# A change to a kernel

A Trainium2 kernel in raw Bass. Each change is traced through the code before it is run; then its result is given, and at the end why.

## The inputs

From the reference program:

~~~python
kernel_name = 'mk_adj_resnorm_d1_adj_r2_7becdf'
_drawn_inputs = setup_inputs
def setup_inputs(seed: int=0):
    np.random.seed(seed)
    _w = jnp.asarray
    def _rec_inputs():
        import jax
        import jax.numpy as jnp
        _gk = jax.random.key(seed)
        x = -0.0002928 + 1 * jax.random.normal(jax.random.fold_in(_gk, 1), (64, 128, 256), jnp.float32)
        _a = jax.random.bernoulli(jax.random.fold_in(_gk, 2), 0.125, (64, 128, 128))
        _a = jnp.logical_or(_a, jnp.swapaxes(_a, -1, -2))
        _a = jnp.logical_or(_a, jnp.eye(128, dtype=bool))
        adj = _a.astype(jnp.int32)
        return (x, adj)
    x, adj = _rec_inputs()
    def _L0_gnn_setup():
        import jax, jax.numpy as jnp
        import numpy as np
        L = 3
        D = 256
        B, N = (8, 512)
        EPS = 1e-05
        def layernorm(x, gamma, beta):
            mu = jnp.mean(x, axis=-1, keepdims=True)
            var = jnp.var(x, axis=-1, keepdims=True)
            return (x - mu) * jax.lax.rsqrt(var + EPS) * gamma + beta
        key = jax.random.key(seed)
        ks = jax.random.split(key, 12)
        s = 1.0 / np.sqrt(D)
        node_features = jax.random.normal(ks[0], (B, N, D), dtype=jnp.float32)
        adjacency_matrix = jax.random.randint(ks[1], (B, N, N), 0, 2, dtype=jnp.int32)
        return {'node_features': node_features, 'adjacency_matrix': adjacency_matrix, 'attn_w': jax.random.normal(ks[2], (L, 2 * D), dtype=jnp.float32) * (1.0 / np.sqrt(2 * D)), 'attn_b': jax.random.normal(ks[3], (L,), dtype=jnp.float32) * 0.01, 'W1': jax.random.normal(ks[4], (L, D, 4 * D), dtype=jnp.float32) * s, 'b1': jnp.zeros((L, 4 * D), dtype=jnp.float32), 'W2': jax.random.normal(ks[5], (L, 4 * D, D), dtype=jnp.float32) * (1.0 / np.sqrt(4 * D)), 'b2': jnp.zeros((L, D), dtype=jnp.float32), 'g1': jnp.ones((L, D), dtype=jnp.float32), 'beta1': jnp.zeros((L, D), dtype=jnp.float32), 'g2': jnp.ones((L, D), dtype=jnp.float32), 'beta2': jnp.zeros((L, D), dtype=jnp.float32)}
    _L0_gnn_all = _L0_gnn_setup()
    _L0_gnn_in = {k: v for k, v in _L0_gnn_all.items() if k in ('attn_w', 'attn_b', 'W1', 'b1', 'W2', 'b2', 'g1', 'beta1', 'g2', 'beta2')}
    del _L0_gnn_all
    return {'x': x, 'adj': adj, 'L0_gnn_attn_w': _L0_gnn_in['attn_w'], 'L0_gnn_attn_b': _L0_gnn_in['attn_b'], 'L0_gnn_W1': _L0_gnn_in['W1'], 'L0_gnn_b1': _L0_gnn_in['b1'], 'L0_gnn_W2': _L0_gnn_in['W2'], 'L0_gnn_b2': _L0_gnn_in['b2'], 'L0_gnn_g1': _L0_gnn_in['g1'], 'L0_gnn_beta1': _L0_gnn_in['beta1'], 'L0_gnn_g2': _L0_gnn_in['g2'], 'L0_gnn_beta2': _L0_gnn_in['beta2']}
def setup_inputs(seed=0):
    import zlib
    import numpy as np
    out = dict(_drawn_inputs(seed))
    spreads = {'L0_gnn_b1': (0.0, 0.1),
     'L0_gnn_b2': (0.0, 0.1),
     'L0_gnn_g1': (1.0, 0.2),
     'L0_gnn_beta1': (0.0, 0.1),
     'L0_gnn_g2': (1.0, 0.2),
     'L0_gnn_beta2': (0.0, 0.1)}
    factors = {'L0_gnn_attn_b': 64.0}
    for name, (base, spread) in spreads.items():
        noise = np.random.default_rng([zlib.crc32(name.encode()), seed]).standard_normal(out[name].shape)
        drawn = base * np.exp(spread * noise) if base else spread * noise
        out[name] = jnp.asarray(drawn.astype(out[name].dtype))
    for name, factor in factors.items():
        out[name] = (out[name] * factor).astype(out[name].dtype)
    return out
~~~

## The kernel

This version passes the check below. Parts that the changes do not touch are left out, as marked.

~~~python
from contextlib import ExitStack
import concourse.bass as bass
from concourse import mybir
ALU = mybir.AluOpType
ACT = mybir.ActivationFunctionType
F32 = mybir.dt.float32
F32R = mybir.dt.float32r
I32 = mybir.dt.int32
AX_X = mybir.AxisListType.X
P = 128
EPS = 1e-5
MASKED = 1e30
SLOPE = 0.2
def gnn_layers_resnorm_kernel(nc, x, adj, attn_w, attn_b, W1, b1, W2, b2, g1, beta1, g2, beta2, out):
    B, N, D = x.shape
    L, _, F = W1.shape
    G = 4
    NG = B // G
    U = L * NG
    KD = D // P
    KF = F // P
    T = G * N
    GD = G * D
    assert N == P and T == 512 and NG == 16 and KD == 2 and KF == 8
    with ExitStack() as ctx:
        def sb(name, shape, dt=F32):
            return ctx.enter_context(nc.sbuf_tensor(name, shape, dt))
        def psum(name, shape):
            return ctx.enter_context(nc.psum_tensor(name, shape, F32))
        def sem(name):
            return ctx.enter_context(nc.semaphore(name))
        X = sb("X", [P, B * D])
        w1_raw = sb("w1_raw", [P, KD, F])
        w2_raw = sb("w2_raw", [P, KF, D])
        w1_hi = sb("w1_hi", [P, KD, F], F32R)
        w1_lo = sb("w1_lo", [P, KD, F], F32R)
# ... lines 37 to 45 left out
        g1_cols = sb("g1_cols", [P, L, KD])
        beta1_cols = sb("beta1_cols", [P, L, KD])
        b1_cols = sb("b1_cols", [P, L, KF])
        ident = sb("ident", [P, P])
        neg_ident = sb("neg_ident", [P, P])
        neg_ident_r = sb("neg_ident_r", [P, P], F32R)
        minus_half = sb("minus_half", [P, G])
# ... lines 53 to 72 left out
        scratch1 = sb("scratch1", [P, 4, G])
        z1 = sb("z1", [P, GD])
        q = sb("q", [P, GD])
        ht = sb("ht", [P, KD, T])
        ht_hi = sb("ht_hi", [P, KD, T], F32R)
        ht_lo = sb("ht_lo", [P, KD, T], F32R)
        act_out = sb("act_out", [P, 2, T])
        act_hi = sb("act_hi", [P, KF, T], F32R)
        act_lo = sb("act_lo", [P, KF, T], F32R)
        res2 = sb("res2", [P, GD])
        stats2 = sb("stats2", [P, G, 6])
        moments2 = sb("moments2", [P, G, 2])
# ... lines 85 to 87 left out
        moments3 = sb("moments3", [P, G, 2])
        scratch3 = sb("scratch3", [P, 4, G])
        ps_mix = psum("ps_mix", [P, 2, T])
        ps_mlp = psum("ps_mlp", [P, 2, T])
        ps_hid = [psum("ps_hid0", [P, T]), psum("ps_hid1", [P, T])]
        ps_scores = psum("ps_scores", [P, T])
        ps_pt = psum("ps_pt", [P, T])
        params_in = sem("params_in")
        x_in = sem("x_in")
        adj_landed = sem("adj_landed")
        w1_in = sem("w1_in")
# ... lines 99 to 104 left out
        w1_split = sem("w1_split")
        w1_hi_done = sem("w1_hi_done")
        w2_split = sem("w2_split")
        w2_hi_done = sem("w2_hi_done")
        c1_done = sem("c1_done")
        dots_done = sem("dots_done")
        sj_hi_done = sem("sj_hi_done")
        sj_done = sem("sj_done")
        neg_si_done = sem("neg_si_done")
# ... lines 114 to 131 left out
        z1_done = sem("z1_done")
        q_step = sem("q_step")
        zt_mm = sem("zt_mm")
        ht_done = sem("ht_done")
        ht_hi_done = sem("ht_hi_done")
        ht_lo_done = sem("ht_lo_done")
        hid_mm = sem("hid_mm")
        gelu_done = sem("gelu_done")
        act_hi_done = sem("act_hi_done")
        act_lo_done = sem("act_lo_done")
        mlp_mm = sem("mlp_mm")
        res2_done = sem("res2_done")
        stats2_done = sem("stats2_done")
        moments2_done = sem("moments2_done")
        norm2_step = sem("norm2_step")
# ... lines 147 to 151 left out
        moments3_done = sem("moments3_done")
        norm3_step = sem("norm3_step")
        y_done = sem("y_done")
        held = sem("held")
        LAST = (L - 1) * NG
        N_PARAMS = 8 + 2 * KD + L
        def group(u):
            return u % NG
        def layer(u):
            return u // NG
        def xg(u):
            return X[:, bass.ds(group(u) * GD, GD)]
# ... lines 164 to 169 left out
        def col(params, u, c):
            return params[:, bass.ds(layer(u), 1), c]
        def by_graph(ap):
            return ap.rearrange("p (b d) -> p b d", b=G)
        def need(eng, semaphore, value):
            if not isinstance(value, int) or value > 0:
                eng.wait_ge(semaphore, value)
        def hold(eng, semaphore, value):
            need(eng, semaphore, value)
            if not isinstance(value, int):
                eng.sem_inc(held, 1)
        def run_steps(eng, start, step, swap_weights=None, enter_layer=None):
            start()
            step(0, close=None)
            with eng.Fori(0, L - 1) as l:
                if enter_layer is not None:
                    enter_layer(l + 1)
                with eng.Fori(1, NG) as g:
                    step(l * NG + g, close="x")
                if swap_weights is not None:
                    swap_weights(l + 1)
                step(l * NG + NG, close="x")
            with eng.Fori(LAST + 1, U - 3) as t:
                step(t, close="y")
            step(U - 3, close="y", dots=False)
            step(U - 2, close="y", dots=False, scores=False)
            step(U - 1, close="y", dots=False, scores=False, mix=False)
            step(U, close="y", dots=False, scores=False, mix=False, mlp=False)
        ctx.enter_context(nc.allow_non_contiguous_dma(reason="3072 small parameters go down the partitions, once"))
        block = ctx.enter_context(nc.Block())
        @block.sync
        def _(sp):
            def param(dst, src):
                sp.dma_start(dst, src).then_inc(params_in, 16)
            def rows_of(src):
                return src.rearrange("(o l) d -> o l d", o=1).broadcast_to([P, L, src.shape[1]])
            def load_x(g):
                sp.dma_start(by_graph(X[:, bass.ds(g * GD, GD)]),
                             x[bass.ds(g * G, G), :, :].rearrange("b i d -> i b d")).then_inc(x_in, 16)
            def load_adj(u):
                need(sp, blocked_done, u)
                sp.dma_start(by_graph(adj_in[:, :]),
                             adj[bass.ds(group(u) * G, G), :, :].rearrange("b i j -> i b j")
                             ).then_inc(adj_landed, 16)
                hold(sp, adj_landed, 16 * u + 16)
            def load_weights(l):
                need(sp, w1_split, l)
                sp.dma_start(w1_raw[:, :, :], W1[bass.ds(l, 1), :, :].rearrange("o (k p) f -> p (o k) f", p=P)
                             ).then_inc(w1_in, 16)
                need(sp, w2_split, l)
                sp.dma_start(w2_raw[:, :, :], W2[bass.ds(l, 1), :, :].rearrange("o (k p) d -> p (o k) d", p=P)
                             ).then_inc(w2_in, 16)
            def start():
# ... lines 223 to 237 left out
                load_weights(0)
                sp.wait_ge(x_in, 16)
                load_x(1)
                load_adj(1)
                sp.wait_ge(x_in, 32)
                with sp.Fori(2, NG) as g:
                    load_x(g)
                    hold(sp, x_in, 16 * g + 16)
            def step(t, close, dots=True, scores=True, mix=True, mlp=True):
                if close == "y":
                    n = t - 1 - LAST
                    need(sp, stored, 16 * n)
                    sp.dma_start(by_graph(y[:, :]),
                                 x[bass.ds(group(t - 1) * G, G), :, :].rearrange("b i d -> i b d")
                                 ).then_inc(x_first_in, 16)
                if scores:
                    load_adj(t + 2)
                if close == "y":
                    sp.wait_ge(y_done, G * n + G)
                    sp.dma_start(out[bass.ds(group(t - 1) * G, G), :, :].rearrange("b i d -> i b d"),
                                 by_graph(y[:, :])).then_inc(stored, 16)
            run_steps(sp, start, step, enter_layer=load_weights)
            sp.wait_ge(stored, 16 * NG)
        @block.gpsimd
        def _(pool):
            def offsets(u):
                pool.wait_ge(blocked_done, u + 1)
                hold(pool, neg_si_done, u + 1)
                for b in range(G):
                    pool.tensor_scalar(offset[:, b * N:(b + 1) * N], offset[:, b * N:(b + 1) * N], MASKED,
                                       neg_si[:, b:b + 1], ALU.mult, ALU.add).then_inc(offset_done, 1)
            def normalise(n, first, moments_done, moments, scratch, norm_step, src, dst, dst_done):
                var, rstd, nmean, shift = (scratch[:, i, :] for i in range(4))
                pool.wait_ge(moments_done, G * n + G + first)
                hold(pool, dst_done, G * n + first)
                pool.tensor_scalar(var, moments[:, :, 1], EPS, None, ALU.add).then_inc(norm_step, 1)
                pool.tensor_scalar(nmean, moments[:, :, 0], -1.0, None, ALU.mult).then_inc(norm_step, 1)
                pool.wait_ge(norm_step, 4 * n + 2 + first)
                pool.tensor_tensor(rstd, var, minus_half[:, :], ALU.pow).then_inc(norm_step, 1)
                pool.wait_ge(norm_step, 4 * n + 3 + first)
                pool.tensor_tensor(shift, nmean, rstd, ALU.mult).then_inc(norm_step, 1)
                hold(pool, norm_step, 4 * n + 4 + first)
                for b in range(G):
                    pool.tensor_scalar(dst[:, b * D:(b + 1) * D], src[:, b * D:(b + 1) * D], rstd[:, b:b + 1],
                                       shift[:, b:b + 1], ALU.mult, ALU.add).then_inc(dst_done, 1)
            def normalise1(u):
                need(pool, zt_mm, KD * u)
                need(pool, q_step, 2 * u)
                normalise(u, 0, moments1_done, moments1, scratch1, norm1_step, res1, z1, z1_done)
            def residual1(u):
                pool.wait_ge(z1_done, G * u + G)
                pool.wait_ge(c1_done, 1)
                hold(pool, res2_done, 2 * u)
                pool.tensor_tensor(by_graph(q[:, :]), by_graph(z1[:, :]), rows4(g1_rows, u), ALU.mult
                                   ).then_inc(q_step, 1)
                hold(pool, q_step, 2 * u + 1)
                pool.tensor_tensor(by_graph(q[:, :]), by_graph(q[:, :]), rows4(c1_rows, u), ALU.add
                                   ).then_inc(q_step, 1)
# ... lines 296 to 305 left out
            def start():
                for tile in (ident, neg_ident):
                    pool.memset(tile[:, :], 0.0).then_inc(ident_done, 1)
                pool.memset(minus_half[:, :], -0.5).then_inc(norm_const, 1)
                for i, free in enumerate((z2_done, x_scaled, x_done)):
                    pool.memset(res2[:, i:i + 1], 0.0).then_inc(free, 1)
                pool.memset(scratch2[:, 0, 0:1], 0.0).then_inc(norm2_step, 1)
                pool.wait_ge(ident_done, 2)
                for tile, fill in ((ident, 1.0), (neg_ident, -1.0)):
                    pool.affine_select(out=tile[:, :], in_=tile[:, :], compare_op=ALU.not_equal, fill=fill, base=0,
                                       pattern=[[-1, P]], channel_multiplier=1).then_inc(ident_done, 1)
                pool.wait_ge(params_in, 16 * N_PARAMS)
                pool.tensor_tensor(c1_rows[:, :, :], c1_rows[:, :, :], y[:, 0:L * D].rearrange("p (l d) -> p l d", l=L), ALU.add
                                   ).then_inc(c1_done, 1)
                pool.wait_ge(norm_const, 1)
                offsets(0)
                normalise1(0)
                offsets(1)
            def step(t, close, dots=True, scores=True, mix=True, mlp=True):
                if mlp:
                    residual1(t)
                if close:
                    normalise2(t - 1)
                if mix:
                    normalise1(t + 1)
                if scores:
                    offsets(t + 2)
                if close:
                    update_x(t - 1)
                if close == "y":
                    n = t - 1 - LAST
                    normalise(n, 0, moments3_done, moments3, scratch3, norm3_step, y, y, y_done)
            run_steps(pool, start, step)
        @block.scalar
        def _(act):
            def split_weights(l):
                act.wait_ge(w1_in, 16 * l + 16)
                need(act, hid_mm, l * (NG * KF))
                act.activation(w1_hi[:, :, :], w1_raw[:, :, :], ACT.Copy).then_inc(w1_hi_done, 1)
                act.wait_ge(w2_in, 16 * l + 16)
                need(act, mlp_mm, l * (NG * 2))
                act.activation(w2_hi[:, :, :], w2_raw[:, :, :], ACT.Copy).then_inc(w2_hi_done, 1)
            def x_high(u):
                need(act, mix_mm, 2 * u)
                need(act, x_lo_done, u)
                act.activation(x_hi[:, :], xg(u), ACT.Copy).then_inc(x_hi_done, 1)
            def softmax_numerators(u):
                act.wait_ge(neg_max_done, u + 1)
                need(act, pt_mm, u)
                need(act, row_inv_done, u)
                for b in range(G):
                    act.activation(prob[:, b * N:(b + 1) * N], neg_scores[:, b * N:(b + 1) * N], ACT.Exp,
                                   bias=neg_max[:, b:b + 1], scale=-1.0, accum_out=row_sum[:, b:b + 1]
                                   ).then_inc(prob_done, 1)
            def pt_high(u):
                act.wait_ge(pt_mm, u + 1)
                need(act, mix_mm, 2 * u)
                need(act, pt_done, u)
                act.activation(pt_hi[:, :], ps_pt[:, :], ACT.Copy).then_inc(pt_hi_done, 1)
            def h_transposed(u):
                for k in range(KD):
                    act.wait_ge(zt_mm, KD * u + k + 1)
                    if k == 0:
                        need(act, ht_lo_done, u)
                        need(act, hid_mm, KF * u)
                    for dst, done in ((ht, ht_done), (ht_hi, ht_hi_done)):
                        act.activation(dst[:, k, :], ps_mix[:, k, :], ACT.Identity, bias=col(beta1_cols, u, k),
                                       scale=col(g1_cols, u, k)).then_inc(done, 1)
            def gelu(u, c):
                act.wait_ge(hid_mm, KF * u + c + 1)
                need(act, act_lo_done, KF * u + c - 1)
                act.activation(act_out[:, c % 2, :], ps_hid[c % 2][:, :], ACT.Gelu, bias=col(b1_cols, u, c)
                               ).then_inc(gelu_done, 1)
                act.wait_ge(gelu_done, KF * u + c + 1)
                if c == 0:
                    need(act, mlp_mm, 2 * u)
                act.activation(act_hi[:, c, :], act_out[:, c % 2, :], ACT.Copy).then_inc(act_hi_done, 1)
            def start():
                act.wait_ge(x_in, 16)
                x_high(0)
                act.wait_ge(params_in, 16 * N_PARAMS)
                softmax_numerators(0)
                pt_high(0)
                split_weights(0)
                h_transposed(0)
                act.wait_ge(x_in, 32)
                x_high(1)
                softmax_numerators(1)
                pt_high(1)
            def step(t, close, dots=True, scores=True, mix=True, mlp=True):
                if mlp:
                    for c in range(KF):
                        gelu(t, c)
                if scores:
                    x_high(t + 2)
                    softmax_numerators(t + 2)
                if mix:
                    h_transposed(t + 1)
                if scores:
                    pt_high(t + 2)
            run_steps(act, start, step, swap_weights=split_weights)
        @block.vector
        def _(dve):
            def split_weights(l):
                dve.wait_ge(w1_hi_done, l + 1)
                need(dve, hid_mm, l * (NG * KF))
                dve.tensor_tensor(w1_lo[:, :, :], w1_raw[:, :, :], w1_hi[:, :, :].bitcast(F32), ALU.subtract
                                  ).then_inc(w1_split, 1)
                dve.wait_ge(w2_hi_done, l + 1)
                need(dve, mlp_mm, l * (NG * 2))
                dve.tensor_tensor(w2_lo[:, :, :], w2_raw[:, :, :], w2_hi[:, :, :].bitcast(F32), ALU.subtract
                                  ).then_inc(w2_split, 1)
            def token_dots(u):
                dve.wait_ge(x_in, 16 * group(u) + 16)
                need(dve, neg_si_done, u)
                need(dve, sj_done, u)
                for n in range(2 * G):
                    b = n % G
                    sign, weights, dot = (-1.0, wi_rows, si_raw) if n < G else (1.0, wj_rows, sj)
                    need(dve, dots_done, 2 * G * u + n - 1)
                    dve.scalar_tensor_tensor(dot_junk[:, n % 2, :], xb(u, b), sign, row(weights, u), ALU.mult,
                                             ALU.mult, accum_out=dot[:, b:b + 1]).then_inc(dots_done, 1)
                dve.wait_ge(dots_done, 2 * G * u + G)
                need(dve, offset_done, G * u)
                dve.tensor_scalar(neg_si[:, :], si_raw[:, :], bias_attn[:, bass.ds(layer(u), 1)], None, ALU.subtract
                                  ).then_inc(neg_si_done, 1)
                dve.wait_ge(dots_done, 2 * G * u + 2 * G)
                need(dve, scores_mm, u)
                dve.tensor_copy(sj_hi[:, :], sj[:, :]).then_inc(sj_hi_done, 1)
                dve.wait_ge(sj_hi_done, u + 1)
                dve.tensor_tensor(sj_lo[:, :], sj[:, :], sj_hi[:, :].bitcast(F32), ALU.subtract).then_inc(sj_done, 1)
            def compare(u):
                dve.wait_ge(adj_landed, 16 * u + 16)
                need(dve, neg_scores_done, u)
                dve.tensor_tensor(by_graph(offset[:, :]), by_graph(adj_in[:, :]),
                                  neg_ident[:, :].unsqueeze(1).broadcast_to([P, G, N]), ALU.is_le
                                  ).then_inc(blocked_done, 1)
# ... lines 443 to 464 left out
            def add_mix(u):
                dve.wait_ge(row_inv_done, u + 1)
                need(dve, z1_done, G * u)
                for b in range(G):
                    if b % 2 == 0:
                        dve.wait_ge(mix_mm, 2 * u + b // 2 + 1)
                    dve.scalar_tensor_tensor(res1[:, b * D:(b + 1) * D], ps_mix[:, b // 2, (b % 2) * D:(b % 2 + 1) * D],
                                             row_inv[:, b:b + 1], xb(u, b), ALU.mult, ALU.add).then_inc(res1_done, 1)
            def statistics(n, first, src, src_done, per_src, stats, stats_done, moments, moments_done, norm_step):
                need(dve, moments_done, G * n + first)
                for b in range(G):
                    if b % (G // per_src) == 0:
                        dve.wait_ge(src_done, per_src * n + b // (G // per_src) + 1)
                    dve.bn_stats(stats[:, b, :], src[:, b * D:(b + 1) * D]).then_inc(stats_done, 1)
                need(dve, norm_step, 4 * n + first)
                hold(dve, stats_done, G * n + G)
                for b in range(G):
                    dve.bn_aggr(moments[:, b, :], stats[:, b, :]).then_inc(moments_done, 1)
            def statistics1(u):
                statistics(u, 0, res1, res1_done, G, stats1, stats1_done, moments1, moments1_done, norm1_step)
            def h_low(u):
                dve.wait_ge(ht_hi_done, KD * u + KD)
                dve.wait_ge(ht_done, KD * u + KD)
                need(dve, hid_mm, KF * u)
                dve.tensor_tensor(ht_lo[:, :, :], ht[:, :, :], ht_hi[:, :, :].bitcast(F32), ALU.subtract
                                  ).then_inc(ht_lo_done, 1)
            def act_low(u, c):
                dve.wait_ge(act_hi_done, KF * u + c + 1)
                if c == 0:
                    need(dve, mlp_mm, 2 * u)
                dve.tensor_tensor(act_lo[:, c, :], act_out[:, c % 2, :], act_hi[:, c, :].bitcast(F32), ALU.subtract
                                  ).then_inc(act_lo_done, 1)
            def add_mlp(u):
                dve.wait_ge(q_step, 2 * u + 2)
                dve.wait_ge(z2_done, G * u + 1)
                dve.wait_ge(x_scaled, u + 1)
                for i in range(2):
                    dve.wait_ge(mlp_mm, 2 * u + i + 1)
                    dve.tensor_tensor(res2[:, i * T:(i + 1) * T], ps_mlp[:, i, :], q[:, i * T:(i + 1) * T], ALU.add
                                      ).then_inc(res2_done, 1)
            def add_input(u):
                n = u - LAST
                dve.wait_ge(x_done, u + 2)
                dve.wait_ge(x_first_in, 16 * n + 16)
                dve.tensor_tensor(y[:, :], xg(u), y[:, :], ALU.add).then_inc(res3_done, 1)
                statistics(n, 0, y, res3_done, 1, stats3, stats3_done, moments3, moments3_done, norm3_step)
# ... lines 511 to 515 left out
            def start():
                dve.memset(moments2[:, :, :], 0.0).then_inc(moments2_done, 1)
                dve.wait_ge(ident_done, 4)
                dve.tensor_copy(neg_ident_r[:, :], neg_ident[:, :]).then_inc(neg_ident_done, 1)
                dve.wait_ge(params_in, 16 * N_PARAMS)
                token_dots(0)
                compare(0)
                scores_to_mix(0)
                split_weights(0)
                add_mix(0)
                statistics1(0)
                h_low(0)
                token_dots(1)
                compare(1)
                scores_to_mix(1)
                token_dots(2)
            def step(t, close, dots=True, scores=True, mix=True, mlp=True):
                def low(c):
                    if mlp:
                        act_low(t, c)
                if close:
                    add_mlp(t - 1)
                low(0)
                if close:
                    statistics(t - 1, 1, res2, res2_done, 2, stats2, stats2_done, moments2, moments2_done, norm2_step)
                low(1)
                low(2)
                if mix:
                    add_mix(t + 1)
                low(3)
                if mix:
                    statistics1(t + 1)
                low(4)
                if scores:
                    compare(t + 2)
                low(5)
                low(6)
                low(7)
                if scores:
                    masked_scores(t + 2)
                    x_low(t + 2)
                if close == "y":
                    add_input(t - 1)
                if mix:
                    h_low(t + 1)
                if scores:
                    invert_sums(t + 2)
                if dots:
                    token_dots(t + 3)
                if scores:
                    pt_low(t + 2)
            run_steps(dve, start, step, swap_weights=split_weights)
        @block.tensor
        def _(pe):
            def split_product(dst, products, done=None):
                last = None
                for n, (stationary, moving) in enumerate(products):
                    last = pe.matmul(dst, stationary, moving, start=(n == 0), stop=(n == len(products) - 1))
                if done is not None:
                    last.then_inc(done, 1)
            def spread_scores(u):
                pe.wait_ge(sj_done, u + 1)
                need(pe, neg_scores_done, u)
                for b in range(G):
                    split_product(ps_scores[:, b * N:(b + 1) * N],
                                  [(half[:, b:b + 1].broadcast_to([P, N]), neg_ident_r[:, :]) for half in (sj_hi, sj_lo)],
                                  scores_mm if b == G - 1 else None)
            def transpose_probs(u):
                pe.wait_ge(prob_done, G * u + G)
                need(pe, pt_done, u)
                for b in range(G):
                    last = pe.transpose(ps_pt[:, b * N:(b + 1) * N], prob[:, b * N:(b + 1) * N], ident[:, :])
                last.then_inc(pt_mm, 1)
            def mix_neighbours(u):
                pe.wait_ge(pt_done, u + 1)
                pe.wait_ge(x_lo_done, u + 1)
                need(pe, ht_hi_done, KD * u)
                need(pe, ht_done, KD * u)
                for b in range(G):
                    tok, feat = slice(b * N, (b + 1) * N), slice(b * D, (b + 1) * D)
                    split_product(ps_mix[:, b // 2, (b % 2) * D:(b % 2 + 1) * D],
                                  [(pt_hi[:, tok], x_hi[:, feat]), (pt_hi[:, tok], x_lo[:, feat]),
                                   (pt_lo[:, tok], x_hi[:, feat])],
                                  mix_mm if b % 2 else None)
            def transpose_z(u):
                pe.wait_ge(z1_done, G * u + G)
                pe.wait_ge(res1_done, G * u + G)
                for k in range(KD):
                    for b in range(G):
                        last = pe.transpose(ps_mix[:, k, b * N:(b + 1) * N], z1[:, b * D + k * P:b * D + (k + 1) * P],
                                            ident[:, :])
                    last.then_inc(zt_mm, 1)
            def first_product(u, c):
                if c == 0:
                    pe.wait_ge(ht_lo_done, u + 1)
                    pe.wait_ge(w1_split, layer(u) + 1)
                need(pe, gelu_done, KF * u + c - 1)
                cols = slice(c * P, (c + 1) * P)
                split_product(ps_hid[c % 2][:, :],
                              [(w[:, k, cols], h[:, k, :]) for w, h in ((w1_hi, ht_hi), (w1_lo, ht_hi), (w1_hi, ht_lo))
                               for k in range(KD)], hid_mm)
            def second_product(u, b):
                tok = slice(b * N, (b + 1) * N)
                dst = ps_mlp[:, b // 2, (b % 2) * D:(b % 2 + 1) * D]
                if b == 0:
                    pe.wait_ge(w2_split, layer(u) + 1)
                    need(pe, res2_done, 2 * u)
                for c in range(KF):
                    if b == 0:
                        pe.wait_ge(act_hi_done, KF * u + c + 1)
                    pe.matmul(dst, act_hi[:, c, tok], w2_hi[:, c, :], start=(c == 0), stop=False)
                    pe.matmul(dst, act_hi[:, c, tok], w2_lo[:, c, :], start=False, stop=False)
                for c in range(KF):
                    if b == 0:
                        pe.wait_ge(act_lo_done, KF * u + c + 1)
                    last = pe.matmul(dst, act_lo[:, c, tok], w2_hi[:, c, :], start=False, stop=(c == KF - 1))
                if b % 2:
                    last.then_inc(mlp_mm, 1)
            def start():
                pe.wait_ge(ident_done, 4)
                pe.wait_ge(neg_ident_done, 1)
                spread_scores(0)
                transpose_probs(0)
                mix_neighbours(0)
                transpose_z(0)
                spread_scores(1)
                transpose_probs(1)
            def step(t, close, dots=True, scores=True, mix=True, mlp=True):
                if mlp:
                    first_product(t, 0)
                    first_product(t, 1)
# ... lines 647 to 661 left out
                    transpose_probs(t + 2)
                if mlp:
                    second_product(t, 3)
            run_steps(pe, start, step)
_INS = ['x', 'adj', 'L0_gnn_attn_w', 'L0_gnn_attn_b', 'L0_gnn_W1', 'L0_gnn_b1', 'L0_gnn_W2', 'L0_gnn_b2',
        'L0_gnn_g1', 'L0_gnn_beta1', 'L0_gnn_g2', 'L0_gnn_beta2']
_OUTS = [((64, 128, 256), 'float32')]
def kernel(**inputs):
# ... lines 670 to 675 left out
    for name in _INS:
        a = _np.ascontiguousarray(inputs[name])
        arrays[f"in_{name}_dram"] = a
        args.append(nc.dram_tensor(f"in_{name}_dram", a.shape, _mybir.dt.from_np(a.dtype), kind="ExternalInput").ap())
    for i, (shape, dtype) in enumerate(_OUTS):
        dt = _mybir.dt.from_np(_np.dtype(dtype))
        args.append(nc.dram_tensor(f"out_{i}_dram", shape, dt, kind="ExternalOutput").ap())
# ... lines 683 to 687 left out
~~~

## The check

Each version is built for the chip and then run in the instruction-level simulator with its race detector on. The run must end, and the outputs must be finite and agree with the reference within bounds. A version can fail by a data race, a semaphore race, a deadlock, NaN or inf, wrong values, a read of memory that it has not written, or a refusal by the build. The simulator fills memory that was never written with NaN and refuses most reads of bytes that still belong to an earlier tile. The race detector takes semaphore waits and drains, with what follows from them, as order. Queue order serves between TensorE's matmuls and transposes, except in the row-tile case below; on another engine it does not order a compute instruction's write after an earlier compute instruction's read, whatever the distance. It also counts as data races, when nothing orders them, two engines on one PSUM bank and 32-partition quadrant, reads included; two matmuls from different row tiles of one tiling mode into one bank and quadrant; and two Pool instructions in which different Q7 cores both read or both write the same 16 partitions, the cores being counted from each operand's start partition. A wait on an engine's compute instruction covers its earlier compute instructions. Most reads of SBUF or PSUM bytes last written under another tensor's name are refused, padding included.

## Change 1, to the kernel above

~~~diff
--- before.py
+++ after.py
@@ -11,7 +11,7 @@
 EPS = 1e-5
 MASKED = 1e30
 SLOPE = 0.2
-def gnn_layers_resnorm_kernel(nc, x, adj, attn_w, attn_b, W1, b1, W2, b2, g1, beta1, g2, beta2, out):
+def gnn_layers_resnorm_kernel(nc, x, adj, attn_w, attn_b, W1, b1, W2, b2, g1, beta1, g2, beta2, y_dram):
     B, N, D = x.shape
     L, _, F = W1.shape
     G = 4
@@ -46,6 +46,8 @@
         g1_cols = sb("g1_cols", [P, L, KD])
         beta1_cols = sb("beta1_cols", [P, L, KD])
         b1_cols = sb("b1_cols", [P, L, KF])
+        b1_now = sb("b1_now", [P, KF])
+        table_junk = sb("table_junk", [P, 1])
         ident = sb("ident", [P, P])
         neg_ident = sb("neg_ident", [P, P])
         neg_ident_r = sb("neg_ident_r", [P, P], F32R)
@@ -73,10 +75,9 @@
         scratch1 = sb("scratch1", [P, 4, G])
         z1 = sb("z1", [P, GD])
         q = sb("q", [P, GD])
-        ht = sb("ht", [P, KD, T])
-        ht_hi = sb("ht_hi", [P, KD, T], F32R)
-        ht_lo = sb("ht_lo", [P, KD, T], F32R)
-        act_out = sb("act_out", [P, 2, T])
+        zt_hi = sb("zt_hi", [P, KD, T], F32R)
+        zt_lo = sb("zt_lo", [P, KD, T], F32R)
+        act_out = sb("act_out", [P, 4, T])
         act_hi = sb("act_hi", [P, KF, T], F32R)
         act_lo = sb("act_lo", [P, KF, T], F32R)
         res2 = sb("res2", [P, GD])
@@ -107,6 +108,8 @@
         w2_split = sem("w2_split")
         w2_hi_done = sem("w2_hi_done")
         c1_done = sem("c1_done")
+        bias_mm = sem("bias_mm")
+        b1_done = sem("b1_done")
         dots_done = sem("dots_done")
         sj_hi_done = sem("sj_hi_done")
         sj_done = sem("sj_done")
@@ -132,9 +135,8 @@
         z1_done = sem("z1_done")
         q_step = sem("q_step")
         zt_mm = sem("zt_mm")
-        ht_done = sem("ht_done")
-        ht_hi_done = sem("ht_hi_done")
-        ht_lo_done = sem("ht_lo_done")
+        zt_hi_done = sem("zt_hi_done")
+        zt_lo_done = sem("zt_lo_done")
         hid_mm = sem("hid_mm")
         gelu_done = sem("gelu_done")
         act_hi_done = sem("act_hi_done")
@@ -180,21 +182,23 @@
                 eng.sem_inc(held, 1)
         def run_steps(eng, start, step, swap_weights=None, enter_layer=None):
             start()
-            step(0, close=None)
+            step(0, close=False)
             with eng.Fori(0, L - 1) as l:
                 if enter_layer is not None:
                     enter_layer(l + 1)
                 with eng.Fori(1, NG) as g:
-                    step(l * NG + g, close="x")
+                    step(l * NG + g)
                 if swap_weights is not None:
                     swap_weights(l + 1)
-                step(l * NG + NG, close="x")
-            with eng.Fori(LAST + 1, U - 3) as t:
-                step(t, close="y")
-            step(U - 3, close="y", dots=False)
-            step(U - 2, close="y", dots=False, scores=False)
-            step(U - 1, close="y", dots=False, scores=False, mix=False)
-            step(U, close="y", dots=False, scores=False, mix=False, mlp=False)
+                step(l * NG + NG)
+            step(LAST + 1)
+            with eng.Fori(LAST + 2, U - 3) as t:
+                step(t, out=True)
+            step(U - 3, out=True, dots=False)
+            step(U - 2, out=True, dots=False, scores=False)
+            step(U - 1, out=True, dots=False, scores=False, mix=False)
+            step(U, out=True, dots=False, scores=False, mix=False, mlp=False)
+            step(U + 1, out=True, dots=False, scores=False, mix=False, mlp=False, close=False)
         ctx.enter_context(nc.allow_non_contiguous_dma(reason="3072 small parameters go down the partitions, once"))
         block = ctx.enter_context(nc.Block())
         @block.sync
@@ -213,7 +217,8 @@
                              ).then_inc(adj_landed, 16)
                 hold(sp, adj_landed, 16 * u + 16)
             def load_weights(l):
-                need(sp, w1_split, l)
+                need(sp, w1_split, KD * l)
+                need(sp, bias_mm, l)
                 sp.dma_start(w1_raw[:, :, :], W1[bass.ds(l, 1), :, :].rearrange("o (k p) f -> p (o k) f", p=P)
                              ).then_inc(w1_in, 16)
                 need(sp, w2_split, l)
@@ -243,18 +248,18 @@
                 with sp.Fori(2, NG) as g:
                     load_x(g)
                     hold(sp, x_in, 16 * g + 16)
-            def step(t, close, dots=True, scores=True, mix=True, mlp=True):
-                if close == "y":
-                    n = t - 1 - LAST
+            def step(t, dots=True, scores=True, mix=True, mlp=True, close=True, out=False):
+                if out:
+                    n = t - 2 - LAST
                     need(sp, stored, 16 * n)
                     sp.dma_start(by_graph(y[:, :]),
-                                 x[bass.ds(group(t - 1) * G, G), :, :].rearrange("b i d -> i b d")
+                                 x[bass.ds(group(t - 2) * G, G), :, :].rearrange("b i d -> i b d")
                                  ).then_inc(x_first_in, 16)
                 if scores:
                     load_adj(t + 2)
-                if close == "y":
+                if out:
                     sp.wait_ge(y_done, G * n + G)
-                    sp.dma_start(out[bass.ds(group(t - 1) * G, G), :, :].rearrange("b i d -> i b d"),
+                    sp.dma_start(y_dram[bass.ds(group(t - 2) * G, G), :, :].rearrange("b i d -> i b d"),
                                  by_graph(y[:, :])).then_inc(stored, 16)
             run_steps(sp, start, step, enter_layer=load_weights)
             sp.wait_ge(stored, 16 * NG)
@@ -266,7 +271,7 @@
                 for b in range(G):
                     pool.tensor_scalar(offset[:, b * N:(b + 1) * N], offset[:, b * N:(b + 1) * N], MASKED,
                                        neg_si[:, b:b + 1], ALU.mult, ALU.add).then_inc(offset_done, 1)
-            def normalise(n, first, moments_done, moments, scratch, norm_step, src, dst, dst_done):
+            def scale_and_shift(n, first, moments_done, moments, scratch, norm_step, dst_done):
                 var, rstd, nmean, shift = (scratch[:, i, :] for i in range(4))
                 pool.wait_ge(moments_done, G * n + G + first)
                 hold(pool, dst_done, G * n + first)
@@ -276,12 +281,15 @@
                 pool.tensor_tensor(rstd, var, minus_half[:, :], ALU.pow).then_inc(norm_step, 1)
                 pool.wait_ge(norm_step, 4 * n + 3 + first)
                 pool.tensor_tensor(shift, nmean, rstd, ALU.mult).then_inc(norm_step, 1)
+            def normalise(n, first, moments_done, moments, scratch, norm_step, src, dst, dst_done):
+                scale_and_shift(n, first, moments_done, moments, scratch, norm_step, dst_done)
+                rstd, shift = scratch[:, 1, :], scratch[:, 3, :]
                 hold(pool, norm_step, 4 * n + 4 + first)
                 for b in range(G):
                     pool.tensor_scalar(dst[:, b * D:(b + 1) * D], src[:, b * D:(b + 1) * D], rstd[:, b:b + 1],
                                        shift[:, b:b + 1], ALU.mult, ALU.add).then_inc(dst_done, 1)
             def normalise1(u):
-                need(pool, zt_mm, KD * u)
+                need(pool, zt_mm, u)
                 need(pool, q_step, 2 * u)
                 normalise(u, 0, moments1_done, moments1, scratch1, norm1_step, res1, z1, z1_done)
             def residual1(u):
@@ -321,27 +329,27 @@
                 offsets(0)
                 normalise1(0)
                 offsets(1)
-            def step(t, close, dots=True, scores=True, mix=True, mlp=True):
+            def step(t, dots=True, scores=True, mix=True, mlp=True, close=True, out=False):
                 if mlp:
                     residual1(t)
+                if scores:
+                    offsets(t + 2)
+                if out:
+                    scale_and_shift(t - 2 - LAST, 0, moments3_done, moments3, scratch3, norm3_step, y_done)
+                if mix:
+                    normalise1(t + 1)
                 if close:
                     normalise2(t - 1)
-                if mix:
-                    normalise1(t + 1)
-                if scores:
-                    offsets(t + 2)
-                if close:
                     update_x(t - 1)
-                if close == "y":
-                    n = t - 1 - LAST
-                    normalise(n, 0, moments3_done, moments3, scratch3, norm3_step, y, y, y_done)
             run_steps(pool, start, step)
         @block.scalar
         def _(act):
             def split_weights(l):
                 act.wait_ge(w1_in, 16 * l + 16)
                 need(act, hid_mm, l * (NG * KF))
-                act.activation(w1_hi[:, :, :], w1_raw[:, :, :], ACT.Copy).then_inc(w1_hi_done, 1)
+                for k in range(KD):
+                    act.activation(w1_hi[:, k, :], w1_raw[:, k, :], ACT.Copy, scale=g1_cols[:, bass.ds(l, 1), k]
+                                   ).then_inc(w1_hi_done, 1)
                 act.wait_ge(w2_in, 16 * l + 16)
                 need(act, mlp_mm, l * (NG * 2))
                 act.activation(w2_hi[:, :, :], w2_raw[:, :, :], ACT.Copy).then_inc(w2_hi_done, 1)
@@ -362,24 +370,27 @@
                 need(act, mix_mm, 2 * u)
                 need(act, pt_done, u)
                 act.activation(pt_hi[:, :], ps_pt[:, :], ACT.Copy).then_inc(pt_hi_done, 1)
-            def h_transposed(u):
-                for k in range(KD):
-                    act.wait_ge(zt_mm, KD * u + k + 1)
-                    if k == 0:
-                        need(act, ht_lo_done, u)
-                        need(act, hid_mm, KF * u)
-                    for dst, done in ((ht, ht_done), (ht_hi, ht_hi_done)):
-                        act.activation(dst[:, k, :], ps_mix[:, k, :], ACT.Identity, bias=col(beta1_cols, u, k),
-                                       scale=col(g1_cols, u, k)).then_inc(done, 1)
+            def z_high(u):
+                act.wait_ge(zt_mm, u + 1)
+                need(act, hid_mm, KF * u)
+                need(act, zt_lo_done, u)
+                act.activation(zt_hi[:, :, :], ps_mix[:, :, :], ACT.Copy).then_inc(zt_hi_done, 1)
             def gelu(u, c):
                 act.wait_ge(hid_mm, KF * u + c + 1)
-                need(act, act_lo_done, KF * u + c - 1)
-                act.activation(act_out[:, c % 2, :], ps_hid[c % 2][:, :], ACT.Gelu, bias=col(b1_cols, u, c)
-                               ).then_inc(gelu_done, 1)
-                act.wait_ge(gelu_done, KF * u + c + 1)
                 if c == 0:
+                    act.wait_ge(b1_done, layer(u) + 1)
                     need(act, mlp_mm, 2 * u)
-                act.activation(act_hi[:, c, :], act_out[:, c % 2, :], ACT.Copy).then_inc(act_hi_done, 1)
+                need(act, act_lo_done, KF * u + c - 3)
+                for dst, done in ((act_out[:, c % 4, :], gelu_done), (act_hi[:, c, :], act_hi_done)):
+                    act.activation(dst, ps_hid[c % 2][:, :], ACT.Gelu, bias=b1_now[:, c:c + 1]).then_inc(done, 1)
+            def load_table(func):
+                act.activation(table_junk[:, 0:1], ident[:, 0:1], func)
+            def normalise_out(u):
+                n = u - LAST
+                act.wait_ge(norm3_step, 4 * n + 4)
+                for b in range(G):
+                    act.activation(y[:, b * D:(b + 1) * D], y[:, b * D:(b + 1) * D], ACT.Identity,
+                                   bias=scratch3[:, 3, b:b + 1], scale=scratch3[:, 1, b:b + 1]).then_inc(y_done, 1)
             def start():
                 act.wait_ge(x_in, 16)
                 x_high(0)
@@ -387,12 +398,12 @@
                 softmax_numerators(0)
                 pt_high(0)
                 split_weights(0)
-                h_transposed(0)
+                z_high(0)
                 act.wait_ge(x_in, 32)
                 x_high(1)
                 softmax_numerators(1)
                 pt_high(1)
-            def step(t, close, dots=True, scores=True, mix=True, mlp=True):
+            def step(t, dots=True, scores=True, mix=True, mlp=True, close=True, out=False):
                 if mlp:
                     for c in range(KF):
                         gelu(t, c)
@@ -400,21 +411,30 @@
                     x_high(t + 2)
                     softmax_numerators(t + 2)
                 if mix:
-                    h_transposed(t + 1)
+                    z_high(t + 1)
                 if scores:
                     pt_high(t + 2)
+                if out:
+                    normalise_out(t - 2)
+                if mix:
+                    load_table(ACT.Gelu)
             run_steps(act, start, step, swap_weights=split_weights)
         @block.vector
         def _(dve):
             def split_weights(l):
-                dve.wait_ge(w1_hi_done, l + 1)
+                dve.wait_ge(w1_hi_done, KD * l + KD)
                 need(dve, hid_mm, l * (NG * KF))
-                dve.tensor_tensor(w1_lo[:, :, :], w1_raw[:, :, :], w1_hi[:, :, :].bitcast(F32), ALU.subtract
-                                  ).then_inc(w1_split, 1)
+                for k in range(KD):
+                    dve.scalar_tensor_tensor(w1_lo[:, k, :], w1_raw[:, k, :], g1_cols[:, bass.ds(l, 1), k],
+                                             w1_hi[:, k, :].bitcast(F32), ALU.mult, ALU.subtract
+                                             ).then_inc(w1_split, 1)
                 dve.wait_ge(w2_hi_done, l + 1)
                 need(dve, mlp_mm, l * (NG * 2))
                 dve.tensor_tensor(w2_lo[:, :, :], w2_raw[:, :, :], w2_hi[:, :, :].bitcast(F32), ALU.subtract
                                   ).then_inc(w2_split, 1)
+                dve.wait_ge(bias_mm, l + 1)
+                dve.tensor_tensor(b1_now[:, :], ps_hid[0][:, 0:KF], b1_cols[:, bass.ds(l, 1), :].rearrange("p o c -> p (o c)"),
+                                  ALU.add).then_inc(b1_done, 1)
             def token_dots(u):
                 dve.wait_ge(x_in, 16 * group(u) + 16)
                 need(dve, neg_si_done, u)
@@ -482,17 +502,17 @@
                     dve.bn_aggr(moments[:, b, :], stats[:, b, :]).then_inc(moments_done, 1)
             def statistics1(u):
                 statistics(u, 0, res1, res1_done, G, stats1, stats1_done, moments1, moments1_done, norm1_step)
-            def h_low(u):
-                dve.wait_ge(ht_hi_done, KD * u + KD)
-                dve.wait_ge(ht_done, KD * u + KD)
+            def z_low(u):
+                dve.wait_ge(zt_hi_done, u + 1)
                 need(dve, hid_mm, KF * u)
-                dve.tensor_tensor(ht_lo[:, :, :], ht[:, :, :], ht_hi[:, :, :].bitcast(F32), ALU.subtract
-                                  ).then_inc(ht_lo_done, 1)
+                dve.tensor_tensor(zt_lo[:, :, :], ps_mix[:, :, :], zt_hi[:, :, :].bitcast(F32), ALU.subtract
+                                  ).then_inc(zt_lo_done, 1)
             def act_low(u, c):
+                dve.wait_ge(gelu_done, KF * u + c + 1)
                 dve.wait_ge(act_hi_done, KF * u + c + 1)
                 if c == 0:
                     need(dve, mlp_mm, 2 * u)
-                dve.tensor_tensor(act_lo[:, c, :], act_out[:, c % 2, :], act_hi[:, c, :].bitcast(F32), ALU.subtract
+                dve.tensor_tensor(act_lo[:, c, :], act_out[:, c % 4, :], act_hi[:, c, :].bitcast(F32), ALU.subtract
                                   ).then_inc(act_lo_done, 1)
             def add_mlp(u):
                 dve.wait_ge(q_step, 2 * u + 2)
@@ -524,40 +544,37 @@
                 split_weights(0)
                 add_mix(0)
                 statistics1(0)
-                h_low(0)
+                z_low(0)
                 token_dots(1)
                 compare(1)
                 scores_to_mix(1)
                 token_dots(2)
-            def step(t, close, dots=True, scores=True, mix=True, mlp=True):
+            def step(t, dots=True, scores=True, mix=True, mlp=True, close=True, out=False):
                 def low(c):
                     if mlp:
                         act_low(t, c)
                 if close:
                     add_mlp(t - 1)
+                    statistics(t - 1, 1, res2, res2_done, 2, stats2, stats2_done, moments2, moments2_done, norm2_step)
                 low(0)
-                if close:
-                    statistics(t - 1, 1, res2, res2_done, 2, stats2, stats2_done, moments2, moments2_done, norm2_step)
+                if scores:
+                    compare(t + 2)
                 low(1)
-                low(2)
                 if mix:
                     add_mix(t + 1)
+                low(2)
+                if out:
+                    add_input(t - 2)
                 low(3)
                 if mix:
                     statistics1(t + 1)
-                low(4)
-                if scores:
-                    compare(t + 2)
-                low(5)
-                low(6)
-                low(7)
+                for c in range(4, KF):
+                    low(c)
                 if scores:
                     masked_scores(t + 2)
                     x_low(t + 2)
-                if close == "y":
-                    add_input(t - 1)
                 if mix:
-                    h_low(t + 1)
+                    z_low(t + 1)
                 if scores:
                     invert_sums(t + 2)
                 if dots:
@@ -589,8 +606,7 @@
             def mix_neighbours(u):
                 pe.wait_ge(pt_done, u + 1)
                 pe.wait_ge(x_lo_done, u + 1)
-                need(pe, ht_hi_done, KD * u)
-                need(pe, ht_done, KD * u)
+                need(pe, zt_lo_done, u)
                 for b in range(G):
                     tok, feat = slice(b * N, (b + 1) * N), slice(b * D, (b + 1) * D)
                     split_product(ps_mix[:, b // 2, (b % 2) * D:(b % 2 + 1) * D],
@@ -604,16 +620,31 @@
                     for b in range(G):
                         last = pe.transpose(ps_mix[:, k, b * N:(b + 1) * N], z1[:, b * D + k * P:b * D + (k + 1) * P],
                                             ident[:, :])
-                    last.then_inc(zt_mm, 1)
+                last.then_inc(zt_mm, 1)
+            def bias_product(l):
+                pe.wait_ge(w1_in, 16 * l + 16)
+                need(pe, act_hi_done, l * (NG * KF))
+                for c in range(KF):
+                    for k in range(KD):
+                        last = pe.matmul(ps_hid[0][:, c:c + 1], w1_raw[:, k, c * P:(c + 1) * P],
+                                         beta1_cols[:, bass.ds(l, 1), k], start=(k == 0), stop=(k == KD - 1))
+                last.then_inc(bias_mm, 1)
             def first_product(u, c):
+                cols = slice(c * P, (c + 1) * P)
+                dst = ps_hid[c % 2][:, :]
                 if c == 0:
-                    pe.wait_ge(ht_lo_done, u + 1)
-                    pe.wait_ge(w1_split, layer(u) + 1)
-                need(pe, gelu_done, KF * u + c - 1)
-                cols = slice(c * P, (c + 1) * P)
-                split_product(ps_hid[c % 2][:, :],
-                              [(w[:, k, cols], h[:, k, :]) for w, h in ((w1_hi, ht_hi), (w1_lo, ht_hi), (w1_hi, ht_lo))
-                               for k in range(KD)], hid_mm)
+                    pe.wait_ge(w1_split, KD * layer(u) + KD)
+                    pe.wait_ge(zt_hi_done, u + 1)
+                    pe.wait_ge(b1_done, layer(u) + 1)
+                need(pe, act_hi_done, KF * u + c - 1)
+                for n, w in enumerate((w1_hi, w1_lo)):
+                    for k in range(KD):
+                        pe.matmul(dst, w[:, k, cols], zt_hi[:, k, :], start=(n + k == 0), stop=False)
+                if c == 0:
+                    pe.wait_ge(zt_lo_done, u + 1)
+                for k in range(KD):
+                    last = pe.matmul(dst, w1_hi[:, k, cols], zt_lo[:, k, :], start=False, stop=(k == KD - 1))
+                last.then_inc(hid_mm, 1)
             def second_product(u, b):
                 tok = slice(b * N, (b + 1) * N)
                 dst = ps_mlp[:, b // 2, (b % 2) * D:(b % 2 + 1) * D]
@@ -640,7 +671,8 @@
                 transpose_z(0)
                 spread_scores(1)
                 transpose_probs(1)
-            def step(t, close, dots=True, scores=True, mix=True, mlp=True):
+                bias_product(0)
+            def step(t, dots=True, scores=True, mix=True, mlp=True, close=True, out=False):
                 if mlp:
                     first_product(t, 0)
                     first_product(t, 1)
@@ -662,7 +694,7 @@
                     transpose_probs(t + 2)
                 if mlp:
                     second_product(t, 3)
-            run_steps(pe, start, step)
+            run_steps(pe, start, step, swap_weights=bias_product)
 _INS = ['x', 'adj', 'L0_gnn_attn_w', 'L0_gnn_attn_b', 'L0_gnn_W1', 'L0_gnn_b1', 'L0_gnn_W2', 'L0_gnn_b2',
         'L0_gnn_g1', 'L0_gnn_beta1', 'L0_gnn_g2', 'L0_gnn_beta2']
 _OUTS = [((64, 128, 256), 'float32')]
~~~

### Trace

1. Hunks in order.
   - Parameter `out` becomes `y_dram`.
   - `b1_now` [P,8] and `table_junk` [P,1] are added. `ht`, `ht_hi`, `ht_lo` give way to `zt_hi`, `zt_lo`. `act_out` grows from 2 to 4 slots.
   - Semaphores `bias_mm` and `b1_done` are added. `ht_*_done` become `zt_hi_done` and `zt_lo_done`.
   - `run_steps` gains a trailing step `U + 1` and an `out` flag, so output lags by two.
   - SP: `load_weights` waits `w1_split` at `KD * l` and `bias_mm` at `l`. `y` traffic moves to `t - 2`.
   - Pool: `scale_and_shift` is split out of `normalise`, `zt_mm` is now one per group, and the step order changes.
   - ACT: weights are scaled by `g1_cols`, with `z_high`, a double Gelu per chunk, `load_table` and `normalise_out`.
   - DVE: `w1_lo` comes from `scalar_tensor_tensor`, a `bias_mm` wait and a `b1_now` add end `split_weights`, then `z_low` and a new step order.
   - PE: `bias_product` on `ps_hid[0]`, new waits in `first_product`, and `bias_product(0)` last in `start`.

2. Parameter rename. The store on SP uses `y_dram[bass.ds(group(t - 2) * G, G), ...]`, and `out` is now a Boolean in `step`. The SBUF tensor `y` keeps its own name, so no shadowing follows.

3. Space. Two 4 KiB tensors replace three of 4 KiB, `act_out` gains 4 KiB, and `b1_now` plus `table_junk` add 36 bytes. Per partition the growth is negligible.

4. Operand legality. `bias_product` multiplies `w1_raw[:, k, c * P:(c + 1) * P]` (fp32, 128x128) by `beta1_cols[:, bass.ds(l, 1), k]` (fp32, 128x1) into `ps_hid[0][:, c:c + 1]`. Eight columns sit in one 2 KiB bank. Each column's group opens with `start` and closes before the next opens, so bits cleared by a later `start` never belong to an open group. The `b1_now` add has one PSUM input and one SBUF input, which the Trainium skill permits for VectorE. `ACT.Copy` with a `[P, 1]` scale is an ordinary pointer operand by the skill's account. Nothing here is plainly refused.

5. `w1_split` counts. DVE increments `KD` = 2 times per layer, SP needs `2 * l`, and PE needs `2 * layer + 2`. Values 2, 4, 6 agree. `w1_hi_done` counts the same way, with DVE waiting for `KD * l + KD`. This closes.

6. `zt_mm`. PE increments once per group. `z_high(u)` waits for `u + 1`, and Pool `normalise1(u)` needs `u`. Consistent.

7. Where does the new wait in DVE `split_weights` stand relative to what PE must do first? The lines are `dve.wait_ge(bias_mm, l + 1)` followed by the `b1_now` add. DVE `start` reads:
   After the `params_in` wait: `token_dots(0)`, `compare(0)`, `scores_to_mix(0)`, `split_weights(0)`, `add_mix(0)`, `statistics1(0)`, `z_low(0)`, `token_dots(1)`, `compare(1)`, `scores_to_mix(1)`, `token_dots(2)`.
   So with l = 0, DVE stops inside `split_weights(0)` until `bias_mm` reaches 1, and nothing after it on the DVE stream is issued.

8. Who raises `bias_mm`? Only `last.then_inc(bias_mm, 1)` in `bias_product`. PE `start` reads `spread_scores(0)`, `transpose_probs(0)`, `mix_neighbours(0)`, `transpose_z(0)`, `spread_scores(1)`, `transpose_probs(1)`, `bias_product(0)`. The other call comes through `swap_weights` in the loop, later still.

9. Can PE reach `bias_product(0)` while DVE is parked? `transpose_z(0)` begins with `pe.wait_ge(z1_done, G * u + G)` and `pe.wait_ge(res1_done, G * u + G)`, both 4.
   - The printed `res1_done` increments are in DVE `add_mix`, which stands after `split_weights(0)`.
   - `z1_done` comes from Pool `normalise1(0)`, which waits `moments1_done` >= 4. DVE `statistics1(0)` supplies it, also after `split_weights(0)`.
   - `start` on Pool seeds only `z2_done`, `x_scaled`, `x_done` and `norm2_step`, so neither count is pre-loaded there.
   A second barrier stands behind it: `spread_scores(1)` waits `sj_done` >= 2, produced by DVE `token_dots(1)`, again after `split_weights(0)`.

10. Could the waits be passed by the queue running ahead? PE's reorder window in the Trainium skill pulls only LDWEIGHTS ahead of in-flight matmuls; matmuls keep program order. A semaphore wait ahead of `transpose_z` therefore keeps `bias_product`'s matmuls back. DVE is strict FIFO. The cycle is: DVE `bias_mm` >= 1 needs PE `bias_product(0)`, which needs `res1_done` >= 4, which needs DVE `add_mix(0)` after the wait. Every link is printed, and no data value or timing enters it.

11. Does DVE get that far, so that nothing fails sooner? `token_dots(0)`, `compare(0)` and `scores_to_mix(0)` use PE's `spread_scores(0)` and `transpose_probs(0)`, both ahead of `transpose_z(0)`. ACT runs `x_high(0)`, `softmax_numerators(0)`, `pt_high(0)`, `split_weights(0)` and then halts in `z_high(0)` on `zt_mm` >= 1. ACT's split has `g1_cols` by its `params_in` wait and `w1_raw` by `w1_in`. DVE's `w1_lo` write follows `w1_hi_done` >= 2. In that stretch the new accesses are ordered. `scores_to_mix` is left out in part, but its place in the order is printed.

12. Remaining places, briefly.
   - Later layers: after the inner loop, `swap_weights` on PE precedes `step(l * NG + NG)`, and DVE calls its split at the same point. There PE can reach `bias_product` with its previous step finished, so the ordering problem belongs to `start`.
   - Gelu reads `ps_hid[c % 2]` twice, and `first_product` gates reuse on `act_hi_done`, the later of the two.
   - `act_out` with 4 slots uses `act_low` at `c - 3`, which fits.
   - `y` on output steps: `normalise_out` waits `norm3_step` and SP waits `y_done`, G per group. Group U - 1 is written at step U + 1.
   - `load_table` writes `table_junk` repeatedly from one engine and nobody reads it; between two of these writes stand the next step's `act_lo_done` waits in `gelu`, which follow DVE's waits on later ACT instructions and so order the two.

13. Weighing. The only fault established is the wait cycle of steps 7 to 10. It is certain on every schedule and is met in the prologue, before any of the loop code in step 12. The forecast is that DVE parks on `bias_mm`, PE on `res1_done` and `z1_done`, and ACT, Pool and SP stall behind them: a deadlock.

Verdict before the run: it deadlocks (chance of passing: 3 in 100).

### Result

The version deadlocked.

~~~text
DeadlockException: Deadlock detected!
simulate(): machine quiescent with 15 timeline(s) still parked — deadlock:
  Core 0: PL waits for DVE, DVE waits for PE, PE waits for PL.
  The program has branches, so an instruction said to be still to come may never run.
  Core 0: PL is stuck at I-268 (TensorScalarPtr, kernel.py:278): moments1_done (Sem137) is 0 and must be >= 4. DVE I-1601 (BNStatsAggregate, kernel.py:502) wou
~~~

## Trying a fix

Steps 7 to 10 found it: Pool's `moments1_done` at 0 of 4 is step 9's `z1_done` branch, closing PL–DVE–PE–PL; the message is cut after the `BNStatsAggregate` producer. `bias_product(0)` must precede `transpose_z(0)`; placed after `mix_neighbours(0)`, it inherits parameter order from `sj_done`.

~~~diff
--- before.py
+++ after.py
@@ -669,8 +669,8 @@
                 transpose_probs(0)
                 mix_neighbours(0)
+                bias_product(0)
                 transpose_z(0)
                 spread_scores(1)
                 transpose_probs(1)
-                bias_product(0)
             def step(t, dots=True, scores=True, mix=True, mlp=True, close=True, out=False):
                 if mlp:
~~~

`mix_neighbours(0)` needs only DVE work ahead of `split_weights(0)`, and `w1_in` comes from an unconditional load, so `bias_mm` reaches 1 and DVE goes on to `add_mix(0)`. Counts and space stay unchanged, and `ps_hid[0]` is still free. The loop and the output steps, never reached before, are the remaining risk: a hidden race or a second wait cycle there, with part of the PE order left out. The printed counts agree, so a pass is likely. Chance of passing: 85 in 100.

The patched version passed the check.

The pass confirms that moving `bias_product(0)` ends the circle; the patched version was not run on a chip. It cures the fault without a new wait and gives up no part of the change. The cause's "must precede `transpose_z(0)`" is too strong: the `bias_mm` wait and the `b1_now` add could instead move down the DVE `start`. That `mix_neighbours(0)` "needs only DVE work" is partly a guess: `scores_to_mix` is left out, and `transpose_probs(0)` also waits on `prob_done` from ACT. The SP lines of `start` ahead of `load_weights(0)` are left out as well, so the printed lines show only that the load itself has no wait for l = 0.

## Why change 1 failed

The deciding rule is queue order: a wait on an engine's in-order stream holds back everything after it, so a signal must not depend on work queued behind its own wait. Before the change, `split_weights(0)` on DVE waited on ACT's copies alone, and those needed nothing from PE's `transpose_z(0)`. A chip would hang too (not run): the Trainium skill's "Debugging Trainium Hangs" names unsatisfiable semaphore waits as a cause.

The trace in hindsight. The forecast was right. Steps 7 to 10 decided it. Step 9's list of what Pool's `start` seeds holds for the counts raised ahead of their use. Its memsets also raise `ident_done` and `norm_const`, and a later line raises `c1_done`, but these mark real results, and none of them is a count in the circle. Step 11 is loose where it has `token_dots(0)` and `compare(0)` use PE's work: neither waits for PE, and `token_dots(0)` feeds `spread_scores(0)`. It also says that `scores_to_mix` is left out in part; its whole body is left out, and only its calls are printed. The result still bears the step out: PE waits for Pool, which fits `transpose_z(0)`, and that stands after the `pt_done` and `x_lo_done` waits of `mix_neighbours(0)`. Pool is stuck on `moments1_done`, so DVE's `compare(0)` and `token_dots(0)` had fed `offsets(0)`. The counts in steps 3, 5 and 6 hold, and the pass of the patched version bears out step 12 in the simulator.

To carry over. When a change adds a wait to an engine's stream, find the instructions that must raise that semaphore and check that the waits before them on their own engine do not depend, directly or through other engines, on work queued behind the new wait.
